# A change to a kernel

A Trainium2 kernel in Tile for eight cores. Each change is traced through the code before it is run; then its result is given, and at the end why.

## The inputs

From the reference program:

~~~python
kernel_name = 'mk_early_fusion_d1_tok_img1024_r4_a06761'
~~~

The reference program's inputs, by name, type and shape, before any split over the cores:

~~~text
x: bfloat16 [16, 3, 96, 96]
txt: bfloat16 [16, 77, 256]
L0_tok_ln1_g: bfloat16 [768]
L0_tok_ln1_b: bfloat16 [768]
L0_tok_W_proj: bfloat16 [768, 256]
L0_tok_b_proj: bfloat16 [256]
L0_tok_ln2_g: bfloat16 [256]
L0_tok_ln2_b: bfloat16 [256]
L0_tok_cls_token: bfloat16 [1, 1, 256]
L0_tok_pos_emb: bfloat16 [1, 37, 256]
L0_attn_w_attn: bfloat16 [768, 256]
L0_attn_w_proj: bfloat16 [256, 256]
L0_ffn_gate_w: bfloat16 [256, 8]
L0_ffn_w1: bfloat16 [8, 256, 1024]
L0_ffn_b1: bfloat16 [8, 1024]
L0_ffn_w2: bfloat16 [8, 1024, 256]
L0_ffn_b2: bfloat16 [8, 256]
~~~

## The kernel

This version passes the check below.

~~~python
import numpy as np
import ml_dtypes
import concourse.bass as bass
from concourse import mybir
BF = mybir.dt.bfloat16
F32 = mybir.dt.float32
F16 = mybir.dt.float16
U32 = mybir.dt.uint32
AF = mybir.ActivationFunctionType
ALU = mybir.AluOpType
AX = mybir.AxisListType
RANKS = ("core_a", "core_b", "hbm")
T = 114
CAP = 64
ZR = 101
NEG = -1.0e30
GROUP = [list(range(8))]
def input_shard_spec():
    return {
        "x": (RANKS, None, None, None),
        "txt": (RANKS, None, None),
        "L0_ffn_w1": (RANKS, None, None),
        "L0_ffn_b1": (RANKS, None),
        "L0_ffn_w2": (RANKS, None, None),
        "L0_ffn_b2": (RANKS, None),
    }
def _consts():
    n = np.arange(128)
    ident = np.eye(128, dtype=np.float32)
    mask = np.where(n[None, :] > n[:, None], NEG, 0.0).astype(np.float32)
    tri = (n[:, None] < n[None, :]).astype(np.float32)
    hm = (n[:, None] // 16 == np.arange(8)[None, :]).astype(np.float32)
    base = np.tile(float(CAP) * np.arange(8, dtype=np.float32), (128, 1))
    return np.concatenate([-ident, mask, tri, hm, base], 1)
def _slots():
    q, e, p = np.meshgrid(np.arange(4), np.arange(8), np.arange(16), indexing="ij")
    v = np.concatenate([(e * CAP + q * 16 + p).reshape(-1), np.arange(8)])
    return v.astype(np.float16)[None].repeat(128, 0)
def kernel(tc, ins, outs):
    nc = tc.nc
    E = mybir.EngineType
    with tc.manual_schedule(engines={E.PE, E.DVE, E.Activation, E.SP}):
        _kernel(tc, nc, ins, outs)
def _kernel(tc, nc, ins, outs):
    V, S, P, PE = nc.vector, nc.scalar, nc.gpsimd, nc.tensor
    out = outs[0]
    g = {k[3:] if k.startswith("L0_") else k: v for k, v in ins.items()}
    cmat = _consts()
    cdram = nc.inline_tensor(cmat.astype(ml_dtypes.bfloat16), "cmat")
    io_dram = nc.inline_tensor(_slots(), "slotc")
    with tc.sbuf_pool(name="sb", bufs=1) as sb, tc.psum_pool(name="ps", bufs=7) as ps, tc.psum_pool(name="pd", bufs=1) as pd:
        def bank(shape, dt=F32):
            return ps.tile(shape, dt, name="bank", tag="bank")
        def row(ap):
            return ap.rearrange("(a d) -> a d", a=1)
        S.preload_act_table_set("natural_log_exp_and_others")
        zero = sb.tile([128, 512], BF, name="zero")
        V.memset(zero[:], 0.0)
        ones = sb.tile([128, 128], BF, name="ones")
        V.memset(ones[:], 1.0)
        dummy = pd.tile([128, 512], F32, name="dummy")
        def warm(n, dep=None):
            for _ in range(n):
                rhs = zero[:] if dep is None else dep
                PE.matmul(dummy[0:128, 0 : rhs.free_size()], lhsT=zero[0 : rhs.partition_size(), 0:128], rhs=rhs, start=True, stop=True)
        x36 = sb.tile([36, 16, 6, 16], BF, name="x36")
        xw = sb.tile([36, 6, 16, 16], BF, name="xw")
        wt = sb.tile([128, 2, 3, 256], BF, name="wt")
        gb = sb.tile([128, 2, 2, 3], BF, name="gb")
        ident = sb.tile([128, 128], BF, name="ident")
        P.memset(ident[:], 1.0)
        P.affine_select(out=ident[:], in_=ident[:], pattern=[[1, 128]], compare_op=ALU.is_equal, fill=0.0, base=0, channel_multiplier=-1)
        epsT = sb.tile([128, 1], F32, name="epsT")
        P.memset(epsT[:], 1e-5)
        xc = sb.tile([128, 2, 3, 2, 64], BF, name="xc")
        xsq = sb.tile([128, 2, 3, 2, 64], BF, name="xsq")
        P.memset(xc[:], 0.0)
        P.memset(xsq[:], 0.0)
        wg = sb.tile([128, 2, 3, 256], F16, name="wg")
        hb = sb.tile([T, 2, 256], BF, name="hb")
        pb = sb.tile([T, 256], BF, name="pb")
        P.memset(pb[:], 0.0)
        cst = sb.tile([128, cmat.shape[1]], BF, name="cst")
        bpr = sb.tile([1, 256], BF, name="bpr")
        g2 = sb.tile([ZR, 256], BF, name="g2")
        wa = sb.tile([128, 6, 256], BF, name="wa")
        wp = sb.tile([128, 2, 256], BF, name="wp")
        gw = sb.tile([128, 2, 8], BF, name="gw")
        iota = sb.tile([T, 520], F16, name="iota")
        b1n = sb.tile([8, 128], BF, name="b1n")
        b2r = sb.tile([1, 256], BF, name="b2r")
        w1 = sb.tile([128, 2, 1024], BF, name="w1")
        w2 = sb.tile([128, 8, 256], BF, name="w2")
        e01 = sb.tile([1, 2], BF, name="e01")
        P.memset(e01[:, 0:1], 0.0)
        P.memset(e01[:, 1:2], 1.0)
        for c in range(3):
            (nc.sync, nc.scalar, nc.sync)[c].dma_start(out=x36[c * 12 : c * 12 + 12], in_=g["x"][:, c].rearrange("b (h i) v -> b h (i v)", i=16))
        nc.sync.dma_start(out=wt[:].rearrange("p a c e -> p a (c e)"), in_=g["tok_W_proj"].rearrange("(a p c) e -> p a (c e)", a=2, c=3))
        nc.scalar.dma_start(out=gb[:, 0], in_=g["tok_ln1_g"].rearrange("(a p c) -> p a c", a=2, c=3))
        nc.scalar.dma_start(out=gb[:, 1], in_=g["tok_ln1_b"].rearrange("(a p c) -> p a c", a=2, c=3))
        nc.scalar.dma_start(out=bpr[:], in_=row(g["tok_b_proj"]))
        nc.sync.dma_start(out=hb[37:T], in_=g["txt"].rearrange("b t d -> t b d"))
        nc.sync.dma_start(out=hb[0:1], in_=g["tok_cls_token"][0].unsqueeze(1).to_broadcast([1, 2, 256]))
        nc.sync.dma_start(out=hb[1:37], in_=g["tok_ln2_b"].rearrange("(a b d) -> a b d", a=1, b=1).to_broadcast([36, 2, 256]))
        nc.sync.dma_start(out=pb[0:37], in_=g["tok_pos_emb"][0])
        nc.sync.dma_start(out=g2[:], in_=row(g["tok_ln2_g"]).to_broadcast([ZR, 256]))
        nc.sync.dma_start(out=wa[:], in_=g["attn_w_attn"].rearrange("(j p) c -> p j c", p=128))
        nc.sync.dma_start(out=cst[:], in_=cdram[:, :])
        nc.sync.dma_start(out=wp[:], in_=g["attn_w_proj"].rearrange("(j p) c -> p j c", p=128))
        nc.sync.dma_start(out=gw[:], in_=g["ffn_gate_w"].rearrange("(k p) e -> p k e", p=128))
        nc.sync.dma_start(out=iota[:], in_=io_dram[0:T, :])
        nc.sync.dma_start(out=b1n[:], in_=g["ffn_b1"].rearrange("a (j p) -> (a j) p", p=128))
        nc.sync.dma_start(out=b2r[:], in_=g["ffn_b2"][:, :])
        nc.sync.dma_start(out=w1[:], in_=g["ffn_w1"][0].rearrange("(k p) f -> p k f", p=128))
        nc.sync.dma_start(out=w2[:], in_=g["ffn_w2"][0].rearrange("(k p) f -> p k f", p=128))
        nident = cst[:, 0:128]
        mask = cst[:, 128:256]
        tri = cst[:, 256:384]
        hm = cst[:, 384:392]
        base = cst[:, 392:400]
        warm(6)
        xv = x36[:].rearrange("p i w j -> p w i j")
        V.tensor_copy(xw[:, 0:3], xv[:, 0:3])
        S.copy(xw[:, 3:5], xv[:, 3:5])
        P.tensor_copy(xw[:, 5:6], xv[:, 5:6])
        gf = sb.tile([128, 6], F32, name="gf")
        V.tensor_copy(gf[:], gb[:, 0].rearrange("p a c -> p (a c)"))
        xt_ps = bank([128, 2, 36, 6])
        for w in range(6):
            for ih in range(2):
                PE.matmul(xt_ps[:, ih, :, w], lhsT=xw[:, w, ih * 8 : ih * 8 + 8, :].rearrange("p i j -> p (i j)"), rhs=ident[0:36, 0:36], start=True, stop=True)
        def scale_w(eng, j):
            ih, c = j // 3, j % 3
            if eng is S:
                S.mul(wg[:, ih, c, :], wt[:, ih, c, :], gf[:, j : j + 1])
            else:
                V.tensor_scalar(wg[:, ih, c, :], wt[:, ih, c, :], gf[:, j : j + 1], None, op0=ALU.mult)
        xin = xt_ps[:].rearrange("p a (c b h) w -> p (a c b) (h w)", c=3, b=2)
        V.tensor_copy(xc[:].rearrange("p a c b n -> p (a c b) n")[:, :, 1:37], xin)
        S.activation(xsq[:].rearrange("p a c b n -> p (a c b) n")[:, :, 1:37], xin, AF.Square)
        for j in (0, 1, 2, 3):
            scale_w(V, j)
        for j in (4, 5):
            scale_w(S, j)
        def tok(t, j):
            return t[:, j // 3, j % 3].rearrange("p b n -> p (b n)")[:, 0:ZR]
        su_ps = bank([ZR, 2])
        for j in range(6):
            PE.matmul(su_ps[:, 0:1], lhsT=tok(xc, j), rhs=ones[:, 0:1], start=(j == 0), stop=(j == 5))
        for j in range(6):
            PE.matmul(su_ps[:, 1:2], lhsT=tok(xsq, j), rhs=ones[:, 0:1], start=(j == 0), stop=(j == 5))
        gv_ps = bank([2, 256])
        for j in range(6):
            PE.matmul(gv_ps[:], lhsT=gb[:, :, j // 3, j % 3], rhs=wt[:, j // 3, j % 3, :], start=(j == 0), stop=False)
        PE.matmul(gv_ps[:], lhsT=e01[:], rhs=bpr[:], start=False, stop=True)
        z_ps = bank([ZR, 256])
        for j in range(6):
            PE.matmul(z_ps[:], lhsT=tok(xc, j), rhs=wg[:, j // 3, j % 3, :], start=(j == 0), stop=False)
        st = sb.tile([ZR, 8], F32, name="st")
        sr = sb.tile([ZR, 2], F16, name="sr")
        nmu, mu2, var, l1, is2, nh1, sd = (st[:, i : i + 1] for i in range(7))
        V.tensor_scalar(nmu, su_ps[:, 0:1], -1.0 / 768, None, op0=ALU.mult)
        V.tensor_tensor(mu2, nmu, nmu, op=ALU.mult)
        V.scalar_tensor_tensor(var, su_ps[:, 1:2], 1.0 / 768, mu2, op0=ALU.mult, op1=ALU.subtract)
        V.tensor_scalar(var, var, 0.0, None, op0=ALU.max)
        V.tensor_copy(sr[:, 0:1], nmu)
        S.activation(l1, var, AF.Ln, bias=epsT[0:ZR], scale=1.0)
        S.activation(sr[:, 1:2], l1, AF.Exp, scale=0.5)
        S.activation(is2, l1, AF.Exp, scale=-1.0)
        V.tensor_scalar(nh1, l1, -0.5, None, op0=ALU.mult)
        gv = sb.tile([2, 256], F16, name="gv")
        S.copy(gv[:], gv_ps[:])
        id16 = sb.tile([128, 128], F16, name="id16")
        P.tensor_copy(id16[:], ident[:])
        r_ps = bank([2, ZR], F16)
        PE.transpose(r_ps[:], sr[:], id16[0:ZR, 0:ZR])
        srT = sb.tile([2, ZR], F16, name="srT")
        V.tensor_copy(srT[:], r_ps[:])
        PE.matmul(z_ps[:], lhsT=srT[:], rhs=gv[:], start=False, stop=True)
        waT = sb.tile([128, 2, 768], BF, name="waT")
        def wa_t(half, c):
            t_ps = bank([128, 3, 128], BF)
            for jj in range(3):
                PE.transpose(t_ps[:, jj, :], wa[:, half * 3 + jj, c * 128 : c * 128 + 128], ident[:])
            return t_ps
        def wa_e(t_ps, half, c):
            S.copy(waT[:, c, half * 384 : half * 384 + 384], t_ps[:].rearrange("p a b -> p (a b)"))
        wa_ps = [(wa_t(hf, c), hf, c) for hf in range(2) for c in range(2)]
        wa_e(*wa_ps[0])
        h = sb.tile([T, 2, 256], F32, name="h")
        P.tensor_tensor(h[:], hb[:], pb[:].unsqueeze(1).to_broadcast([T, 2, 256]), op=ALU.add)
        P.memset(g2[0:1], 0.0)
        P.memset(g2[64:65], 0.0)
        bs = sb.tile([ZR, 6], F32, name="bs")
        mv = sb.tile([ZR, 4], F32, name="mv")
        V.bn_stats(bs[:], z_ps[:])
        V.bn_aggr(mv[:, 0:2], bs[:])
        S.activation(mv[:, 2:3], mv[:, 1:2], AF.Ln, bias=epsT[0:ZR], scale=is2)
        S.activation(mv[:, 3:4], mv[:, 2:3], AF.Exp, scale=-0.5, bias=nh1)
        wa_e(*wa_ps[1])
        wa_e(*wa_ps[2])
        zg = sb.tile([ZR, 256], F32, name="zg")
        V.scalar_tensor_tensor(zg[:], z_ps[:], mv[:, 0:1], g2[:], op0=ALU.subtract, op1=ALU.mult)
        xn = sb.tile([T, 2, 256], F16, name="xn")
        xnT = sb.tile([128, 2, 2, T], F16, name="xnT")
        lst = []
        for b in range(2):
            V.scalar_tensor_tensor(h[0:37, b, :], zg[64 * b : 64 * b + 37, :], mv[64 * b : 64 * b + 37, 3:4], h[0:37, b, :], op0=ALU.mult, op1=ALU.add)
            lst.append((sb.tile([T, 6], F32, name=f"lb{b}"), sb.tile([T, 4], F32, name=f"lm{b}")))
            V.bn_stats(lst[b][0][:], h[:, b, :])
            V.bn_aggr(lst[b][1][:, 0:2], lst[b][0][:])
        def rstd(mm, n):
            S.activation(mm[:, 2:3], mm[:, 1:2], AF.Ln, bias=epsT[0:n], scale=1.0)
            S.activation(mm[:, 3:4], mm[:, 2:3], AF.Exp, scale=-0.5)
        hmx = sb.tile([128, 8, T], F16, name="hmx")
        P.tensor_copy(hmx[:], hm.unsqueeze(2).to_broadcast([128, 8, T]))
        id32 = sb.tile([128, 128], F32, name="id32")
        P.tensor_copy(id32[:], ident[:])
        wpT = sb.tile([128, 2, 264], F16, name="wpT")
        wp_ps = bank([128, 2, 2, 128], BF)
        for c in range(2):
            for jj in range(2):
                PE.transpose(wp_ps[:, c, jj, :], wp[:, jj, c * 128 : c * 128 + 128], ident[:])
        cm_ps = bank([128, 8])
        for k in range(2):
            PE.matmul(cm_ps[:], lhsT=ones[:], rhs=gw[:, k, :], start=(k == 0), stop=(k == 1))
        xt = []
        for b in range(2):
            rstd(lst[b][1], T)
            V.tensor_scalar(xn[:, b, :], h[:, b, :], lst[b][1][:, 0:1], lst[b][1][:, 3:4], op0=ALU.subtract, op1=ALU.mult)
            t_ps = bank([128, 2, 128], F16)
            for c in range(2):
                PE.transpose(t_ps[:, c, 0:T], xn[:, b, c * 128 : c * 128 + 128], id16[0:T, 0:T])
            xt.append(t_ps)
        wa_e(*wa_ps[3])
        gwc = sb.tile([128, 2, 8], F32, name="gwc")
        gwb = sb.tile([128, 2, 8], F16, name="gwb")
        qT = sb.tile([128, 2, 2, T], F16, name="qT")
        kT = sb.tile([128, 2, 2, T], F16, name="kT")
        kx = sb.tile([128, 2, 2, 8, T], F16, name="kx")
        va = sb.tile([T, 2, 16, 17], F16, name="va")
        P.memset(va[:, :, :, 16:17], 1.0)
        for b in range(2):
            V.tensor_copy(xnT[:, :, b, :], xt[b][:, :, 0:T])
            k_ps = bank([128, 2, T])
            for hc in range(2):
                for c in range(2):
                    PE.matmul(k_ps[:, hc, :], lhsT=waT[:, c, 256 + hc * 128 : 384 + hc * 128], rhs=xnT[:, c, b], start=(c == 0), stop=(c == 1))
            S.copy(kT[:, b], k_ps[:])
            q_ps = bank([128, 2, T])
            for hc in range(2):
                for c in range(2):
                    PE.matmul(q_ps[:, hc, :], lhsT=waT[:, c, hc * 128 : hc * 128 + 128], rhs=xnT[:, c, b], start=(c == 0), stop=(c == 1))
            S.mul(qT[:, b], q_ps[:], 0.25)
        def mk_kx(b, hc):
            V.tensor_tensor(kx[:, b, hc], kT[:, b, hc].unsqueeze(1).to_broadcast([128, 8, T]), hmx[:], op=ALU.mult)
        def vmat(b):
            v_ps = bank([T, 256])
            for c in range(2):
                PE.matmul(v_ps[:], lhsT=xnT[:, c, b, :], rhs=waT[:, c, 512:768], start=(c == 0), stop=(c == 1))
            S.copy(va[:, b, :, 0:16], v_ps[:].rearrange("p (h d) -> p h d", h=16))
        mx = sb.tile([T, 2, 4, 4], BF, name="mx")
        pT = sb.tile([T, 2, 16, T], F16, name="pT")
        pM = sb.tile([T, 2, 16, T], F16, name="pM")
        on = sb.tile([T, 2, 256], F16, name="on")
        rec = sb.tile([T, 2, 16], F32, name="rec")
        oT = sb.tile([128, 2, 2, T], F16, name="oT")
        h2 = sb.tile([T, 2, 256], F32, name="h2")
        lg = sb.tile([T, 2, 8], F32, name="lg")
        hl = sb.tile([T, 2, 8], F32, name="hl")
        hT = sb.tile([128, 2, 2, T], F32, name="hT")
        def pass1(b, qd):
            hc, e0 = qd // 2, (qd % 2) * 4
            s_ps = bank([T, 4, T])
            PE.matmul(s_ps[:], lhsT=ident[0:T, 0:T], rhs=mask[0:T, 0:T].unsqueeze(1).to_broadcast([T, 4, T]), start=True, stop=False)
            PE.matmul(s_ps[:], lhsT=qT[:, b, hc, :], rhs=kx[:, b, hc, e0 : e0 + 4, :], start=False, stop=True)
            V.tensor_reduce(mx[:, b, qd, :], s_ps[:], axis=AX.X, op=ALU.max)
        def pass2(b, qd):
            hc, e0 = qd // 2, (qd % 2) * 4
            st_ps = bank([T, 4, T])
            for e in range(4):
                PE.matmul(st_ps[:, e, :], lhsT=kx[:, b, hc, e0 + e, :], rhs=qT[:, b, hc, :], start=True, stop=False)
                PE.matmul(st_ps[:, e, :], lhsT=mx[:, b, qd, e : e + 1].to_broadcast([T, T]), rhs=nident[0:T, 0:T], start=False, stop=True)
            sl = slice(qd * 4, qd * 4 + 4)
            S.activation(pT[:, b, sl, :], st_ps[:], AF.Exp)
            P.affine_select(out=pM[:, b, sl, :], in_=pT[:, b, sl, :], pattern=[[0, 4], [1, T]], compare_op=ALU.is_ge, fill=0.0, base=0, channel_multiplier=-1)
        def pv(b, qd, o_ps):
            for e in range(4):
                hh = qd * 4 + e
                PE.matmul(o_ps[:, hh, :], lhsT=pM[:, b, hh, :], rhs=va[:, b, hh, :], start=True, stop=True)
        def norm(b, o_ps):
            V.reciprocal(rec[:, b, :], o_ps[:, :, 16])
            V.tensor_tensor(on[:, b, :].rearrange("p (h d) -> p h d", h=16), o_ps[:, :, 0:16], rec[:, b, :].unsqueeze(2).to_broadcast([T, 16, 16]), op=ALU.mult)
        def proj(b):
            t_ps = bank([128, 2, 128], F16)
            for c in range(2):
                PE.transpose(t_ps[:, c, 0:T], on[:, b, c * 128 : c * 128 + 128], id16[0:T, 0:T])
            S.copy(oT[:, b], t_ps[:, :, 0:T])
            y_ps = bank([T, 264])
            for c in range(2):
                PE.matmul(y_ps[:], lhsT=oT[:, b, c, :], rhs=wpT[:, c, :], start=(c == 0), stop=(c == 1))
            return y_ps
        def h_logits(b):
            t_ps = bank([128, 2, 128])
            for c in range(2):
                PE.transpose(t_ps[:, c, 0:T], h[:, b, c * 128 : c * 128 + 128], id32[0:T, 0:T])
            S.copy(hT[:, b], t_ps[:, :, 0:T])
        def h_logits2(b):
            l_ps = bank([T, 8])
            for c in range(2):
                PE.matmul(l_ps[:], lhsT=hT[:, b, c, :], rhs=gwc[:, c, :], start=(c == 0), stop=(c == 1))
            V.tensor_copy(hl[:, b, :], l_ps[:])
        mk_kx(0, 0)
        vmat(0)
        pass1(0, 0)
        mk_kx(0, 1)
        pass1(0, 1)
        vmat(1)
        for k in range(2):
            V.scalar_tensor_tensor(gwc[:, k, :], cm_ps[:], -1.0 / 256, gw[:, k, :], op0=ALU.mult, op1=ALU.add)
        V.tensor_copy(gwb[:], gwc[:])
        pass1(0, 2)
        S.copy(wpT[:, :, 0:256], wp_ps[:].rearrange("p c a b -> p c (a b)"))
        h_logits(0)
        pass2(0, 0)
        pass1(0, 3)
        mk_kx(1, 0)
        pass2(0, 1)
        wg_ps = bank([128, 2, 8])
        for c in range(2):
            for k in range(2):
                PE.matmul(wg_ps[:, c, :], lhsT=wp[:, k, c * 128 : c * 128 + 128], rhs=gwb[:, k, :], start=(k == 0), stop=(k == 1))
        V.tensor_copy(wpT[:, :, 256:264], wg_ps[:])
        h_logits2(0)
        pass1(1, 0)
        pass2(0, 2)
        mk_kx(1, 1)
        pass1(1, 1)
        h_logits(1)
        pass2(0, 3)
        o0 = bank([T, 16, 17])
        pv(0, 0, o0)
        pass1(1, 2)
        pv(0, 1, o0)
        h_logits2(1)
        pass2(1, 0)
        pv(0, 2, o0)
        pass1(1, 3)
        pass2(1, 1)
        pv(0, 3, o0)
        norm(0, o0)
        pass2(1, 2)
        o1 = bank([T, 16, 17])
        pv(1, 0, o1)
        y0 = proj(0)
        pass2(1, 3)
        pv(1, 1, o1)
        m8 = sb.tile([T, 2, 8], F32, name="m8")
        ix = sb.tile([T, 2, 8], U32, name="ix")
        ef = sb.tile([T, 2], F32, name="ef")
        oh = sb.tile([T, 2, 8], BF, name="oh")
        D = sb.tile([T, 2, 512], F16, name="D")
        xn2 = sb.tile([T, 2, 256], F16, name="xn2")
        rk = sb.tile([T, 2], F32, name="rk")
        junk = sb.tile([T, 2, 8], F32, name="junk")
        pr = sb.tile([T, 2, 4], F32, name="pr")
        sm = [sb.tile([T, 4], F32, name=f"sm{b}") for b in range(2)]
        sbn = [sb.tile([T, 6], F32, name=f"sbn{b}") for b in range(2)]
        def route(b, y_ps):
            V.tensor_tensor(lg[:, b, :], y_ps[:, 256:264], hl[:, b, :], op=ALU.add)
            V.max(m8[:, b, :], lg[:, b, :])
            V.max_index(ix[:, b, :], m8[:, b, :], lg[:, b, :])
            V.tensor_tensor(h2[:, b, :], y_ps[:, 0:256], h[:, b, :], op=ALU.add)
            V.tensor_copy(ef[:, b : b + 1], ix[:, b, 0:1])
            V.tensor_scalar(oh[:, b, :], iota[:, 512:520], ef[:, b : b + 1], None, op0=ALU.is_equal)
            V.bn_stats(sbn[b][:], h2[:, b, :])
            V.bn_aggr(sm[b][:, 0:2], sbn[b][:])
            rstd(sm[b], T)
        def slots(b):
            c_ps = bank([T, 8])
            PE.matmul(c_ps[:], lhsT=ones[0:1, 0:T], rhs=base[0:1, :], start=True, stop=False)
            if b == 1:
                PE.matmul(c_ps[:], lhsT=ones[0:T, 0:T], rhs=oh[:, 0, :], start=False, stop=False)
            PE.matmul(c_ps[:], lhsT=tri[0:T, 0:T], rhs=oh[:, b, :], start=False, stop=True)
            V.scalar_tensor_tensor(junk[:, b, :], c_ps[:], 1.0, oh[:, b, :], op0=ALU.mult, op1=ALU.mult, accum_out=rk[:, b : b + 1])
            V.tensor_scalar(D[:, b, :], iota[:, 0:512], rk[:, b : b + 1], None, op0=ALU.is_equal)
            V.tensor_scalar(xn2[:, b, :], h2[:, b, :], sm[b][:, 0:1], sm[b][:, 3:4], op0=ALU.subtract, op1=ALU.mult)
        def prob(b):
            V.scalar_tensor_tensor(pr[:, b, 0:1], m8[:, b, 0:1], -1.0, sm[b][:, 3:4], op0=ALU.mult, op1=ALU.mult)
            S.activation(junk[:, b, :], lg[:, b, :], AF.Exp, bias=pr[:, b, 0:1], scale=sm[b][:, 3:4], accum_out=pr[:, b, 1:2])
            V.reciprocal(pr[:, b, 2:3], pr[:, b, 1:2])
        xd = sb.tile([128, 8, 2, 4, 16], F16, name="xd")
        d_ps = [None, None]
        def dispatch(b):
            for c in range(2):
                if b == 0:
                    d_ps[c] = bank([128, 4, 8, 16])
                PE.matmul(d_ps[c][:], lhsT=xn2[:, b, c * 128 : c * 128 + 128], rhs=D[:, b, :], start=(b == 0), stop=(b == 1))
        U = sb.tile([128, 2, 4, T], F16, name="U")
        def u_t(b):
            u_ps = bank([128, 4, T], F16)
            for q in range(4):
                PE.transpose(u_ps[:, q, :], D[:, b, q * 128 : q * 128 + 128], id16[0:T, 0:T])
            return u_ps
        route(0, y0)
        pv(1, 2, o1)
        pv(1, 3, o1)
        norm(1, o1)
        slots(0)
        y1 = proj(1)
        dispatch(0)
        route(1, y1)
        prob(0)
        slots(1)
        prob(1)
        dispatch(1)
        for c in range(2):
            src = d_ps[c][:].rearrange("p q e s -> p e q s")
            if c == 0:
                V.tensor_copy(xd[:, :, c], src)
            else:
                S.copy(xd[:, :, c], src)
        for b in range(2):
            V.tensor_copy(U[:, b], u_t(b)[:])
        bt_ps = bank([128, 8], BF)
        PE.transpose(bt_ps[:], b1n[:], ident[0:8, 0:8])
        b1 = sb.tile([128, 8], F32, name="b1")
        V.tensor_copy(b1[:], bt_ps[:])
        xr = sb.tile([128, 8, 2, 64], F16, name="xr")
        yd = sb.tile([128, 4, 256], BF, name="yd")
        yr = sb.tile([128, 4, 256], BF, name="yr")
        fin = [sb.tile([T, 256], BF, name=f"fin{b}") for b in range(2)]
        allf = [sb.tile([T, 8, 256], BF, name=f"allf{b}") for b in range(2)]
        with tc.collective(replica_groups=GROUP, shared_outs=[xr[:], yr[:], allf[0][:], allf[1][:]], sems=4) as cc:
            s1, s2, s3, s4 = cc.sems
            n1 = cc.remote_dma_broadcast_einops(
                xr[:].rearrange("p r k c -> p r (k c)"), xd[:].rearrange("p r k q c -> p r (k q c)"), remote_sem=s1, rearrange="R p S c -> S p R c"
            )
            cc.wait_inc(s1, n1, acquire=[xr[:]])
            hT2 = sb.tile([128, 8, 4, 8, 16], BF, name="hT2")
            ya = [bank([128, 256]) for _ in range(4)]
            for q in range(4):
                PE.matmul(ya[q][:], lhsT=ones[0:1, :], rhs=b2r[:], start=True, stop=False)
            warm(4, xd[:, :, 0])
            def second(f, q):
                PE.matmul(ya[q][:], lhsT=hT2[:, f, q].rearrange("a r p -> a (r p)"), rhs=w2[:, f, :], start=False, stop=(f == 7))
            for f in range(8):
                f_ps = bank([128, 8, 4, 16])
                for k in range(2):
                    PE.matmul(f_ps[:], lhsT=w1[:, k, f * 128 : f * 128 + 128], rhs=xr[:, :, k, :], start=(k == 0), stop=(k == 1))
                S.activation(hT2[:, f].rearrange("a q r p -> a r q p"), f_ps[:], AF.Gelu, bias=b1[:, f : f + 1])
                if f >= 2:
                    for q in range(4):
                        second(f - 2, q)
            for q in range(4):
                second(6, q)
            for q in range(4):
                second(7, q)
            for q in range(4):
                if q % 2 == 0:
                    V.tensor_copy(yd[:, q, :], ya[q][:])
                else:
                    S.copy(yd[:, q, :], ya[q][:])
            n2 = cc.remote_dma_broadcast_einops(yr[:], yd[:], remote_sem=s2, rearrange="R (S p) q c -> S (R p) q c")
            cc.wait_inc(s2, n2, acquire=[yr[:]])
            warm(4, hT2[:, 7])
            for b in range(2):
                c_ps = bank([T, 256])
                for q in range(4):
                    PE.matmul(c_ps[:], lhsT=U[:, b, q, :], rhs=yr[:, q, :], start=(q == 0), stop=(q == 3))
                V.scalar_tensor_tensor(fin[b][:], c_ps[:], pr[:, b, 2:3], h2[:, b, :], op0=ALU.mult, op1=ALU.add)
                sem = (s3, s4)[b]
                n3 = cc.remote_dma_broadcast_einops(allf[b][:], fin[b][:], remote_sem=sem, repeat="R p c -> S p R c")
            for b in range(2):
                cc.wait_inc((s3, s4)[b], n3, acquire=[allf[b][:]])
        ov = out.rearrange("(r b) t d -> t b r d", b=2)
        nc.sync.dma_start(out=ov[:, 0], in_=allf[0][:])
        nc.scalar.dma_start(out=ov[:, 1], in_=allf[1][:])
~~~

## The check

Each version is built for the chip and then run in the instruction-level simulator with its race detector on. The run must end, and the outputs must be finite and agree with the reference within bounds. A version can fail by a data race, a semaphore race, a deadlock, NaN or inf, wrong values, a read of memory that it has not written, or a refusal by the build. The simulator fills memory that was never written with NaN and refuses most reads of bytes that still belong to an earlier tile. Tile gives a tile its slot at its first write; tiles of one tag take their slots in the order in which the code first writes them, while other ready work may be reordered; a deadlock over slots is found when the kernel is built.

## Change 1, to the kernel above

~~~diff
--- before.py
+++ after.py
@@ -2,6 +2,7 @@
 import ml_dtypes
 import concourse.bass as bass
 from concourse import mybir
+from concourse.replica_groups import get_cc_xor_peer_info
 BF = mybir.dt.bfloat16
 F32 = mybir.dt.float32
 F16 = mybir.dt.float16
@@ -430,7 +431,6 @@
         xr = sb.tile([128, 8, 2, 64], F16, name="xr")
         yd = sb.tile([128, 4, 256], BF, name="yd")
         yr = sb.tile([128, 4, 256], BF, name="yr")
-        fin = [sb.tile([T, 256], BF, name=f"fin{b}") for b in range(2)]
         allf = [sb.tile([T, 8, 256], BF, name=f"allf{b}") for b in range(2)]
         with tc.collective(replica_groups=GROUP, shared_outs=[xr[:], yr[:], allf[0][:], allf[1][:]], sems=4) as cc:
             s1, s2, s3, s4 = cc.sems
@@ -469,11 +469,17 @@
                 c_ps = bank([T, 256])
                 for q in range(4):
                     PE.matmul(c_ps[:], lhsT=U[:, b, q, :], rhs=yr[:, q, :], start=(q == 0), stop=(q == 3))
-                V.scalar_tensor_tensor(fin[b][:], c_ps[:], pr[:, b, 2:3], h2[:, b, :], op0=ALU.mult, op1=ALU.add)
-                sem = (s3, s4)[b]
-                n3 = cc.remote_dma_broadcast_einops(allf[b][:], fin[b][:], remote_sem=sem, repeat="R p c -> S p R c")
-            for b in range(2):
-                cc.wait_inc((s3, s4)[b], n3, acquire=[allf[b][:]])
+                V.scalar_tensor_tensor(allf[b][:, 0, :], c_ps[:], pr[:, b, 2:3], h2[:, b, :], op0=ALU.mult, op1=ALU.add)
+            for arm in tc.SwitchCoreId([mybir.EngineType.Pool], n=512):
+                me = arm.logical % 8
+                if me:
+                    to = get_cc_xor_peer_info(arm.logical, me, node_id_4=arm.node_id_4)
+                    for b, sem in enumerate((s3, s4)):
+                        cc.remote_dma(allf[b][:, me, :], allf[b][:, 0, :], remote_sem=sem, pid=to.peer_pid, routing_id=to.peer_routing_id, dma_engine_mask=to.peer_dma_mask)
+                else:
+                    masks = [get_cc_xor_peer_info(arm.logical ^ r, r, node_id_4=arm.node_id_4).peer_dma_mask for r in range(1, 8)]
+                    for b, sem in enumerate((s3, s4)):
+                        cc.wait_inc(sem, sum(m.bit_count() for m in masks), acquire=[allf[b][:]])
         ov = out.rearrange("(r b) t d -> t b r d", b=2)
         nc.sync.dma_start(out=ov[:, 0], in_=allf[0][:])
         nc.scalar.dma_start(out=ov[:, 1], in_=allf[1][:])
~~~

### Trace

**Step 1. The diff in order.**
- Import hunk: adds `get_cc_xor_peer_info`; touches no buffer.
- Tile hunk: removes the two `fin` tiles, each [114, 256] bf16. `allf[0]` and `allf[1]`, each [114, 8, 256] bf16, remain.
- Combine hunk: the last `scalar_tensor_tensor` writes `allf[b][:, 0, :]` instead of `fin[b][:]`.
- Send hunk: the two eight-way broadcasts are replaced by a switch on the core id on Pool. Cores with `me` nonzero issue two `cc.remote_dma` calls, into slot `me`, on s3 and s4.
- Wait hunk: `cc.wait_inc` on s3 and s4, formerly on every core, now stands only in the `me == 0` arm.
- The two output DMAs are unchanged and read all of `allf[0]` and `allf[1]`.

**Step 2. Space and names.** Removing `fin` frees 2 x 512 = 1024 bytes per partition and nothing is added. No later line names `fin`: its writer and its only reader (the broadcast source) both leave in this diff.

**Step 3. The new vector write.** The output `allf[b][:, 0, :]` has 114 partitions and 256 contiguous bf16 elements in SBUF. The inputs are `c_ps` in PSUM, `pr[:, b, 2:3]` as a per-partition scalar and `h2[:, b, :]` in SBUF. Only one tensor comes from PSUM, and the Trainium skill allows a VectorE instruction one tensor input from PSUM. The accumulation flags are untouched: q = 0 starts, q = 3 stops, and each `c_ps` is a fresh tile of tag `bank`. The operands are legal.

**Step 4. Does the send read its slot before VectorE has written it?** For core 3, b = 0, VectorE writes `allf[0][:, 0, :]` and then `cc.remote_dma(allf[b][:, me, :], allf[b][:, 0, :], ...)` names the same local bytes as its source. That is a read after write through a tile access, which Tile orders with its own semaphore. VectorE is in the manual-schedule set and Pool is not, but that setting concerns order of issue. The named operand closes the question.

**Step 5. Which bytes land on core 0?**
- Core 1: `me = 1`, XOR 1 gives peer 0, destination slot 1.
- Core 4: `me = 4`, peer 0, slot 4.
- Core 7: `me = 7`, peer 0, slot 7.
- Core 0 fills its own slot 0 through VectorE.

The slots are disjoint, so the remote writes do not meet core 0's vector write. The output view `(r b) t d -> t b r d` puts slot r at rank r, which matches the former `S p R c` layout. Core 0's order is right.

**Step 6. Semaphore totals on core 0.** For sender r, the wait side evaluates `get_cc_xor_peer_info(arm.logical ^ r, r)`. With `arm.logical` = 0 mod 8, the first argument is sender r's id. The sender evaluates the same function with `arm.logical` = that id and `me` = r, so the masks agree. The wait sums the bit counts of seven masks, r = 1 to 7. s3 takes seven sends for b = 0 and s4 seven for b = 1. The Trainium skill says that each participating DMA engine's last descriptor adds 1, after that engine's data has landed. If `remote_dma` follows that count, the sum requires every sender's full completion. How `remote_dma` counts its mask is not printed; no fault is drawn from that.

**Step 7. Removed waits.** Formerly all eight cores ran `cc.wait_inc((s3, s4)[b], n3, acquire=[allf[b][:]])`. Cores 1 to 7 now run none on s3 or s4, and no core sends to them on those semaphores. The missing waits therefore neither hang nor leave a stray increment there. The s1 and s2 exchanges keep their waits.

**Step 8. Who writes slots 1 to 7 on cores 1 to 7?** Listing every writer of `allf` on core 3:
- `V.scalar_tensor_tensor(allf[b][:, 0, :], ...)` writes slot 0 only.
- `cc.remote_dma(allf[b][:, me, :], allf[b][:, 0, :], pid=to.peer_pid, ...)` writes slot 3 of the peer, core 0; it leaves core 3's own slot 3 alone.
- Other cores direct their sends to core 0 alone: the XOR of an id with its own `me` always clears the low three bits.
- No memset of `allf` exists, and the broadcast that used to fill all eight slots is gone.

On core 3, slots 1 to 7 of both tiles are therefore never written: 7 x 512 = 3584 bytes on each of 114 partitions, per tile.

**Step 9. Are those slots read?** `nc.sync.dma_start(out=ov[:, 0], in_=allf[0][:])` and its `nc.scalar` twin stand after the switch and outside any arm, so every core executes them. On core 3 each reads all eight slots. Slot 0 holds finite values (core 3's rows, which also land at rank 0's place); slots 1 to 7 hold the simulator's NaN fill. The DMA copies those bytes to ranks 1 to 7 of core 3's `out`. Seven of the eight cores thus emit NaN in seven eighths of their output, on every schedule. Core 0 alone is complete.

**Step 10. Could the check ignore the other cores?** The input spec shards over ranks, and no output spec is printed. If only core 0's output were compared and nothing objected to the NaN copies, the result would be right. No printed line says so, and the passing code delivered a whole output on every core.

**Step 11. Remaining places.** On the sending cores the output DMAs and the sends both only read slot 0, so they do not conflict. On core 0 the acquire covers `allf[b][:]` before the output DMAs read it. The switch enumerates up to 512 arms; whether the bookkeeping of `wait_inc` is per arm is not shown.

**Step 12. Weighing.** The certain defect is in steps 8 and 9: cores 1 to 7 read unwritten slots and store NaN into their outputs. Its root is a read of unwritten memory. Because that memory is filled with NaN rather than refused, the expected first sign is a non-finite output. A pass would require that core 0's output alone counts. The forecast is a failure by NaN.

Verdict before the run: it produces NaN or inf (chance of passing: 32 in 100).

### Result

The version read memory that it had not written, or went out of bounds.

~~~text
concourse.bass_interp.WorkerFailure: Worker process crashed during simulation: 2 (exit code 1), 3 (exit code 1), 4 (exit code 1), 5 (exit code 1), 6 (exit code 1), 7 (exit code 1), 8 (exit code 1)
Worker 2 raised RuntimeError: Attempt to read data for sbuf tensor allf0_647 (id: 86) accessed memory that's partially uninitialized
(The other workers' errors are in this exception's `raised`, and on stderr.)
~~~

## Why change 1 failed

Another version passed the same check. Against the failing version:

~~~diff
--- before.py
+++ after.py
@@ -218,6 +218,9 @@
         P.tensor_copy(hmx[:], hm.unsqueeze(2).to_broadcast([128, 8, T]))
         id32 = sb.tile([128, 128], F32, name="id32")
         P.tensor_copy(id32[:], ident[:])
+        allf = [sb.tile([T, 8, 256], BF, name=f"allf{b}") for b in range(2)]
+        for b in range(2):
+            P.memset(allf[b][:, 1:8, :], 0.0)
         wpT = sb.tile([128, 2, 264], F16, name="wpT")
         wp_ps = bank([128, 2, 2, 128], BF)
         for c in range(2):
@@ -431,7 +434,6 @@
         xr = sb.tile([128, 8, 2, 64], F16, name="xr")
         yd = sb.tile([128, 4, 256], BF, name="yd")
         yr = sb.tile([128, 4, 256], BF, name="yr")
-        allf = [sb.tile([T, 8, 256], BF, name=f"allf{b}") for b in range(2)]
         with tc.collective(replica_groups=GROUP, shared_outs=[xr[:], yr[:], allf[0][:], allf[1][:]], sems=4) as cc:
             s1, s2, s3, s4 = cc.sems
             n1 = cc.remote_dma_broadcast_einops(
~~~

On cores 1 to 7 the only write to the local `allf[b]` is `V.scalar_tensor_tensor(allf[b][:, 0, :], ...)`, slot 0. Their `cc.remote_dma(allf[b][:, me, :], allf[b][:, 0, :], ...)` fills slot `me` of core 0, and the broadcast that filled all eight slots everywhere is gone. After the switch every core still runs `nc.sync.dma_start(out=ov[:, 0], in_=allf[0][:])`, a read of all eight slots, seven of them unwritten on cores 1 to 7. The message names `allf0` and calls the bytes partially uninitialized; the only other local read of `allf[0]`, the source of `cc.remote_dma`, takes the written slot 0, so that DMA is the reader. The seven failing workers, 2 to 8, fit cores 1 to 7 if workers count from 1. The deciding rule is the check's, repeated by the message: unwritten memory may as a rule not be read.

`P.memset(allf[b][:, 1:8, :], 0.0)`, with the tile creation moved before it, gives those slots defined bytes on both tiles. It makes the read legal but completes no gather: cores 1 to 7 then output zeros for ranks 1 to 7. Since that passes, the check likely compares only core 0.

On a chip the DMA would likely copy stale SBUF bytes into those seven outputs while core 0 stays complete (not run). Only the checker objects, as far as core 0's result counts. In the first kernel the `repeat="R p c -> S p R c"` broadcast protected this read.

The trace in hindsight. The cause was found, but the predicted symptom was wrong. Steps 8 and 9 decided it: slots 1 to 7, 7 x 512 = 3584 bytes per partition per tile, are read unwritten.

Step 12 is false: "filled with NaN rather than refused"; the read itself raised an error. Step 9's "The DMA copies those bytes" and "Seven of the eight cores thus emit NaN" are false in this run for the same reason.

Step 7's "The missing waits" is false: `cc.wait_inc` executes nothing where it stands and only declares a count, and on every core the output DMAs after the join wait for the largest arm total, up to which the join pads the other arms. Its conclusion that nothing hangs there stands.

Step 6's count rested on unprinted `remote_dma` behaviour; the passing version keeps those lines, which settles it for the simulator. Step 10's doubt is likely answered yes. Step 11's meaning of `n=512` was a guess.

To carry over. When an all-core broadcast becomes a send to one core, list for every other core which slots of the receive tile are still written, and compare that with each whole-tile read after the switch. Expect the simulator to refuse the partly unwritten read before any NaN reaches an output.
